# A change to a kernel

A Trainium2 kernel in Tile. Each change is traced through the code before it is run; then its result is given, and at the end why.

## The inputs

From the reference program:

~~~python
kernel_name = 'mk_adaln_d1_jaxref_r4_51b11c'
_drawn_inputs = setup_inputs
def setup_inputs(seed: int=0):
    np.random.seed(seed)
    _w = jnp.asarray
    def _L0_attn_setup():
        import jax, jax.numpy as jnp
        import numpy as np
        EMBED_DIM = 256
        NUM_HEADS = 16
        HEAD_DIM = EMBED_DIM // NUM_HEADS
        key = jax.random.key(seed)
        k1, k2, k3, k4 = jax.random.split(key, 4)
        B, S, D = (2, 512, EMBED_DIM)
        x = jax.random.normal(k1, (B, S, D), dtype=jnp.float32)
        xpos = jax.random.randint(k2, (B, S), 0, 512, dtype=jnp.int32)
        qkv_w = jax.random.normal(k3, (3 * D, D), dtype=jnp.float32) * D ** (-0.5)
        proj_w = jax.random.normal(k4, (D, D), dtype=jnp.float32) * D ** (-0.5)
        proj_b = jnp.zeros((D,), dtype=jnp.float32)
        return {'x': x, 'xpos': xpos, 'qkv_w': qkv_w, 'proj_w': proj_w, 'proj_b': proj_b}
    _L0_attn_in = _L0_attn_setup()
    def _L0_ffn_setup():
        import jax, jax.numpy as jnp
        import numpy as np
        B, T, D, H, R, N = (16, 256, 256, 64, 64, 8)
        key = jax.random.key(seed)
        ks = jax.random.split(key, 8)
        s = lambda k, shape, fan: jax.random.normal(k, shape, jnp.float32) / np.sqrt(fan)
        return {'x': jax.random.normal(ks[0], (B, T, D), jnp.float32), 'W_base': s(ks[1], (D, D), D), 'b_base': jnp.zeros((D,), jnp.float32), 'W_enc': s(ks[2], (N, D, H), D), 'b_enc': jnp.zeros((N, H), jnp.float32), 'W_dec': s(ks[3], (N, H, D), H), 'b_dec': jnp.zeros((N, D), jnp.float32), 'W_down': s(ks[4], (N, D, R), D), 'b_down': jnp.zeros((N, R), jnp.float32), 'W_up': s(ks[5], (N, R, D), R), 'b_up': jnp.zeros((N, D), jnp.float32), 'connected_idx': jnp.arange(N, dtype=jnp.int32)}
    _L0_ffn_in = _L0_ffn_setup()
    _L0_c = _w((lambda *s: np.random.randn(*s).astype(np.float32) * 0.05)(4, 256))
    _L0_wmod = _w((lambda *s: np.random.randn(*s).astype(np.float32) * 0.05)(256, 6 * 256) * 256 ** (-0.5))
    _d = {'L0_attn_x': _L0_attn_in['x'], 'L0_attn_xpos': _L0_attn_in['xpos'], 'L0_attn_qkv_w': _L0_attn_in['qkv_w'], 'L0_attn_proj_w': _L0_attn_in['proj_w'], 'L0_attn_proj_b': _L0_attn_in['proj_b'], 'L0_ffn_W_base': _L0_ffn_in['W_base'], 'L0_ffn_b_base': _L0_ffn_in['b_base'], 'L0_ffn_W_enc': _L0_ffn_in['W_enc'], 'L0_ffn_b_enc': _L0_ffn_in['b_enc'], 'L0_ffn_W_dec': _L0_ffn_in['W_dec'], 'L0_ffn_b_dec': _L0_ffn_in['b_dec'], 'L0_ffn_W_down': _L0_ffn_in['W_down'], 'L0_ffn_b_down': _L0_ffn_in['b_down'], 'L0_ffn_W_up': _L0_ffn_in['W_up'], 'L0_ffn_b_up': _L0_ffn_in['b_up'], 'L0_ffn_connected_idx': _L0_ffn_in['connected_idx'], 'L0_c': _L0_c, 'L0_wmod': _L0_wmod}
    _x0 = _d['L0_attn_x']
    _d['L0_attn_x'] = jax.random.normal(jax.random.fold_in(jax.random.key(seed), 1), (4, 1024, 256), dtype=_x0.dtype)
    del _x0
    return _d
def setup_inputs(seed=0):
    import zlib
    import numpy as np
    out = dict(_drawn_inputs(seed))
    spreads = {'L0_attn_proj_b': (0.0, 0.565),
     'L0_ffn_b_base': (0.0, 0.316),
     'L0_ffn_b_enc': (0.0, 0.1),
     'L0_ffn_b_dec': (0.0, 0.1),
     'L0_ffn_b_down': (0.0, 0.472),
     'L0_ffn_b_up': (0.0, 0.343)}
    factors = {'L0_attn_qkv_w': 2.818, 'L0_attn_proj_w': 2.766}
    for name, (base, spread) in spreads.items():
        noise = np.random.default_rng([zlib.crc32(name.encode()), seed]).standard_normal(out[name].shape)
        drawn = base * np.exp(spread * noise) if base else spread * noise
        out[name] = jnp.asarray(drawn.astype(out[name].dtype))
    for name, factor in factors.items():
        out[name] = (out[name] * factor).astype(out[name].dtype)
    return out
~~~

## The kernel

This version passes the check below. Parts that the changes do not touch are left out, as marked.

~~~python
from contextlib import ExitStack
import concourse.bass as bass
import concourse.tile as tile
from concourse import mybir
from concourse.masks import make_identity
from concourse._compat import with_exitstack
F32 = mybir.dt.float32
F32R = mybir.dt.float32r
I32 = mybir.dt.int32
U32 = mybir.dt.uint32
AF = mybir.ActivationFunctionType
ALU = mybir.AluOpType
AX = mybir.AxisListType
PSUM = bass.MemoryType.PSUM
P = 128
HD = 16
HG = 4
# ... lines 18 to 42 left out
):
    nc = tc.nc
    B, S, D = x.shape
    NE, _, FH = w_enc.shape
    R = w_down.shape[2]
    NT = S // P
    NC = D // P
    NG = D // (HG * HD)
    GC = P // (HG * HD)
    NPAIR = NE // 2
    SCALE = HD ** -0.5
    HALF = 512
    NH = S // HALF
    TH = HALF // P
    cst = ctx.enter_context(tc.tile_pool(name="cst", bufs=1))
    big = ctx.enter_context(tc.tile_pool(name="big", bufs=3, space=PSUM))
    accp = ctx.enter_context(tc.tile_pool(name="accp", bufs=1, space=PSUM))
    mscp = ctx.enter_context(tc.tile_pool(name="mscp", bufs=1, space=PSUM))
    def big_tile(shape, name):
        return big.tile(shape, F32, tag="big", name=name)
    def msc_tile(shape, name):
        return mscp.tile(shape, F32, tag="msc", name=name)
# ... lines 65 to 73 left out
    mean_w = cst.tile([P, P], F32, name="mean_w")
# ... lines 75 to 110 left out
    wdec = cst.tile([P, NPAIR, D], F32, name="wdec")
    fbias = cst.tile([P, NE * NC + NPAIR], F32, name="fbias")
    bdec_of = lambda e, c: fbias[:, e * NC + c : e * NC + c + 1]
    benc_of = lambda pr: fbias[:, NE * NC + pr : NE * NC + pr + 1]
# ... lines 115 to 124 left out
    with tc.tile_pool(name="stage", bufs=1) as stage:
# ... lines 126 to 159 left out
        for o in range(3 * NC):
            pt = big_tile([P, NC, P], f"pt_{o}")
# ... lines 162 to 178 left out
        for o in range(NC):
            pt = big_tile([P, NC, P], f"pp_{o}")
            for c in range(NC):
                nc.tensor.transpose(pt[:, c, :], pn[:, o, c * P : (c + 1) * P], ident)
            nc.vector.tensor_copy(wproj[:, :, o * P : (o + 1) * P], pt)
        for b in range(B):
            pg = big_tile([P, 2, D], f"pg_{b}")
            for n, m in enumerate((2, 5)):
# ... lines 187 to 194 left out
            sg = stage.tile([P, 2, D], F32, tag="sg", name=f"sg_{b}", bufs=2)
            nc.vector.tensor_scalar(sg, pg, 0.0, 2.0, ALU.is_ge, ALU.mult)
            ab = stage.tile([P, 2, D], F32, tag="ab", name=f"ab_{b}", bufs=2)
            nc.vector.tensor_scalar_add(sg, sg, -1.0)
            nc.vector.tensor_tensor(ab, pg, sg, ALU.mult)
            nc.vector.scalar_tensor_tensor(ab, ab, 0.25, sg, ALU.max, ALU.mult)
            nc.sync.dma_start(gates[b].unsqueeze(0), ab[0:1])
        pf = big_tile([P, NE * NC + NPAIR], "pf")
        nc.tensor.transpose(pf, fb, ident[: NE * NC + NPAIR, : NE * NC + NPAIR])
        nc.vector.tensor_copy(fbias, pf)
        nc.vector.tensor_copy(connf, conn_i)
        neg = stage.tile([P, NE], F32, name="neg")
        nc.vector.tensor_scalar(neg, connf, 0.0, float(NE), ALU.is_lt, ALU.mult)
        nc.vector.tensor_tensor(connf, connf, neg, ALU.add)
        nc.vector.tensor_scalar(connf, connf, 0.0, float(NE - 1), ALU.max, ALU.min)
        upper = stage.tile([P, 1], F32, name="upper")
        nc.vector.tensor_scalar(upper, part_f, float(R), float(-R), ALU.is_ge, ALU.mult)
        part_r = cst.tile([P, 1], F32, name="part_r")
        nc.vector.tensor_tensor(part_r, part_f, upper, ALU.add)
    wp = ctx.enter_context(tc.tile_pool(name="wp", bufs=2))
    st = ctx.enter_context(tc.tile_pool(name="st", bufs=3))
    FULL = 0.86
    later = []
    def defer(steps, f):
        later.append([steps, f])
    def tick():
        for entry in list(later):
            entry[0] -= 1
# ... lines 223 to 232 stand in the diff
        s = {}
        def stats(t):
            if t == 0:
                s["mv"] = st.tile([P, TH, 2], F32, tag="mv", name=f"mv_{name}")
            bs = st.tile([P, 6], F32, tag="bs", name=f"bs_{name}_{t}")
            nc.vector.bn_stats(bs, src_of(t))
            nc.vector.bn_aggr(s["mv"][:, t, :], bs)
        def spread():
            ve = st.tile([P, TH], F32, tag="ve", name=f"ve_{name}")
            nc.vector.tensor_scalar_add(ve, s["mv"][:, :, 1], EPS)
            s["rstd"] = st.tile([P, TH], F32, tag="rstd", name=f"rstd_{name}")
            nc.gpsimd.tensor_tensor(s["rstd"], ve, neghalf, ALU.pow)
            s["xh"] = wp.tile([P, TH, D], F32, tag="half", name=f"xh_{name}", bufs=3)
        def centre(t):
            eng = nc.vector if last else nc.gpsimd
            eng.tensor_scalar(
                s["xh"][:, t, :],
                src_of(t),
                s["mv"][:, t, 0:1],
                s["rstd"][:, t : t + 1],
                ALU.subtract,
# ... lines 254 to 260 stand in the diff
                dst_of()[:, c, half * HALF : (half + 1) * HALF],
                pt.rearrange("p t q -> p (t q)"),
                AF.Identity,
# ... lines 264 to 278 stand in the diff
                CA,
                b,
# ... lines 281 to 291 stand in the diff
        def part(n, which, h, c, s={}):
            hT = hT_of[b]
            key = (which, b, ch)
            hs = slice(h * HALF, (h + 1) * HALF)
            if c == 0:
                if h == 0:
                    full[key] = wp.tile(
                        [P, S], F32, tag=f"{which}full", name=f"{which}full_{b}_{ch}", bufs=1
                    )
                    split[key] = wp.tile(
                        [P, 2, S], F32R, tag=f"{which}hl", name=f"{which}hl_{b}_{ch}", bufs=1
                    )
                s[key, h] = msc_tile([P, HALF], f"p{which}_{b}_{ch}_{h}")
            pq = s[key, h]
            nc.tensor.matmul(
                pq,
                wqkv[:, c, n * D + ch * P : n * D + (ch + 1) * P],
                hT[:, c, hs],
                start=(c == 0),
                stop=(c == NC - 1),
            )
            if c == NC - 1:
                fu, hl = full[key], split[key]
                nc.scalar.copy(fu[:, hs], pq)
                nc.gpsimd.tensor_copy(hl[:, 0, hs], fu[:, hs])
                nc.gpsimd.tensor_tensor(
                    hl[:, 1, hs], fu[:, hs], hl[:, 0, hs].bitcast(F32), ALU.subtract
                )
        return [
            ("D", FULL, [lambda n=n, w=w, h=h, c=c: part(n, w, h, c) for c in range(NC)])
            for n, w in enumerate("qk")
            for h in range(NH)
        ]
    def v_all(b):
        def part(u, t, s={}):
            hT = hT_of[b]
            if t == 0:
                s[b, u] = msc_tile([P, 2, D], f"pvp_{b}_{u}")
            pv = s[b, u]
            t0 = (2 * u + t) * P
            for c in range(NC):
                nc.tensor.matmul(
                    pv[:, t, :],
                    hT[:, c, t0 : t0 + P],
                    wqkv[:, c, 2 * D : 3 * D],
                    start=(c == 0),
                    stop=(c == NC - 1),
                )
            if t == 1:
                for g in range(NG):
                    va = vaug[(b * NG + g) % NV]
                    nc.vector.tensor_copy(
                        va[:, 2 * u : 2 * u + 2, :, 0::2],
                        pv[:, :, g * HG * HD : (g + 1) * HG * HD].rearrange(
                            "p t (j e) -> p t j e", e=HD
                        ),
                    )
        return [("D", FULL, [lambda u=u, t=t: part(u, t) for t in range(2)]) for u in range(NT // 2)]
    duos = {}
    def expand(b, g, i):
        ch, r0 = g // GC, (g % GC) * HG * HD
        for which, order in (("q", (0, 0, 1, 1)), ("k", (0, 1, 0, 1))):
            hl = split[which, b, ch]
            t = wp.tile([P, S], F32R, tag=f"{which}64", name=f"{which}64_{b}_{g}_{i}", bufs=3)
            r = slice(r0 + 2 * i * HD, r0 + (2 * i + 2) * HD)
            for n, part in sorted(enumerate(order), key=lambda x: x[1]):
                nc.sync.dma_start(t[n::4, :].bitcast(F32), hl[r, part, :].bitcast(F32))
            duos[which, b, g, i] = t
    def strips(b, g):
        ch, r0 = g // GC, (g % GC) * HG * HD
        for which, tiles in (("k", ks), ("q", qs)):
            nc.sync.dma_start(
                tiles[(b * NG + g) % 2][0::2, :], full[which, b, ch][r0 : r0 + HG * HD, :]
            )
    aT_of = {}
    urgent = []
    def row_max(b, g):
        n = (b * NG + g) % 2
        mx = st.tile([P, NH, HG, NT], F32, tag="mx", name=f"mx_{b}_{g}", bufs=2)
        def to_row():
            pm = msc_tile([P, P], f"pmx_{b}_{g}")
            nc.tensor.transpose(pm, mpad[n], ident)
            mrow = st.tile([HG * NT, P], F32, tag="mrow", name=f"mrow_{b}_{g}", bufs=2)
            nc.vector.tensor_copy(mrow, pm[: HG * NT, :])
            nc.sync.dma_start(mdram[n].rearrange("j (t c) -> (j t) c", c=P), mrow)
            defer(1, lambda: nc.sync.dma_start(qs[n][1::STRIP, :], mdram[n]))
        for i in range(2):
            q, k = duos["q", b, g, i], duos["k", b, g, i]
            for qt in range(NT):
                for h in range(NH):
                    ps = big_tile([P, 2, HALF], f"ps_{b}_{g}_{qt}_{h}_{i}")
                    for a in range(2):
                        r = slice(a * DUO, (a + 1) * DUO)
                        nc.tensor.matmul(
                            ps[:, a, :],
                            q[r, qt * P : (qt + 1) * P],
                            k[r, h * HALF : (h + 1) * HALF],
# ... lines 389 to 391 left out
                    nc.vector.tensor_reduce(
                        mx[:, h, 2 * i : 2 * i + 2, qt], ps, AX.X, ALU.max, negate=True
                    )
                    if i == 1 and qt == NT - 1 and h == NH - 1:
                        nc.vector.tensor_tensor(
                            mpad[n][:, : HG * NT].rearrange("p (j t) -> p j t", t=NT),
                            mx[:, 0],
# ... lines 399 to 405 stand in the diff
        few = [GC * HG * HALF // P, P]
        rs = st.tile([P, few[0]], F32, tag="rs", name=f"rs_{b}_{ch}_{h}", bufs=2)
        nc.sync.dma_start(rs, sdram[n].rearrange("j (a c) -> (j a) c", c=few[0]))
        def flip():
            nc.vector.reciprocal(rs, rs)
            nc.sync.dma_start(rdram[n].rearrange("j (a c) -> (j a) c", c=few[0]), rs)
        def back():
            su = wp.tile([P, HALF], F32, tag="su", name=f"su_{b}_{ch}_{h}", bufs=1)
            nc.sync.dma_start(su, rdram[n].unsqueeze(1).to_broadcast([GC * HG, HD, HALF]))
            defer(1, lambda: scaled(b, ch, h, su))
        defer(1, flip)
        defer(2, back)
# ... lines 418 to 423 stand in the diff
        ch, r0 = g // GC, (g % GC) * HG * HD
        acc = {}
        def weigh(h, kt, es):
            if kt == 0:
                acc[h] = accp.tile([P, HALF], F32, tag="acc", name=f"pv_{b}_{g}_{h}")
            for j in range(HG):
                nc.tensor.matmul(
                    acc[h][j * STRIP : (j + 1) * STRIP, :],
                    va[:, kt, j, :],
                    es[j // 2][:, j % 2, :],
                    start=(kt == 0),
                    stop=(kt == NT - 1),
                )
            if kt == NT - 1:
                if b not in aT_of:
                    aT_of[b] = wp.tile([P, NC, S], F32, tag="aT", name=f"aT_{b}", bufs=2)
                ou = wp.tile([P, HALF], F32, tag="ou", name=f"ou_{b}_{g}_{h}", bufs=1)
# ... lines 441 to 450 stand in the diff
                r = slice(j * STRIP, (j + 1) * STRIP)
                nc.tensor.matmul(
                    pair[j // 2][:, j % 2, :],
                    k[r, kt * P : (kt + 1) * P],
                    q[r, h * HALF : (h + 1) * HALF],
                    start=True,
                    stop=True,
                )
            es = []
            for i in range(2):
                e = wp.tile([P, 2, HALF], F32, tag="es", name=f"es_{b}_{g}_{h}_{kt}_{i}", bufs=4)
                nc.scalar.activation(e, pair[i], AF.Exp, scale=SCALE)
                es.append(e)
            return lambda: weigh(h, kt, es)
# ... lines 465 to 470 stand in the diff
            for h in range(NH):
                nc.sync.dma_start(
                    s["x"][:, h * TH : (h + 1) * TH, :], src[:, h * TH : (h + 1) * TH, :]
                )
            s["gt"] = wp.tile([P, 2, D], F32, tag="gt", name=f"gt_{b}", bufs=1)
            nc.sync.dma_start(s["gt"], gates[b].partition_broadcast(P))
        def per_chunk(t):
            return t.unsqueeze(1).to_broadcast([P, NC, D])
        def gate_proj():
            ga = s["gt"][:, 0, :]
            s["wpg"] = wp.tile([P, NC, D], F32, tag="wg", name=f"wpg_{b}", bufs=1)
            nc.gpsimd.tensor_tensor(s["wpg"], wproj, per_chunk(ga), ALU.mult)
            s["gpb"] = wp.tile([P, D], F32, tag="gxb", name=f"gpb_{b}", bufs=1)
            nc.gpsimd.tensor_tensor(s["gpb"], ga, pb, ALU.mult)
        def biased(u, what):
            xs = s["x"][:, 2 * u : 2 * u + 2, :]
# ... lines 487 to 493 stand in the diff
                    s["po"][:, t, :],
                    aT_of[b][:, c, t0 : t0 + P],
                    s["wpg"][:, c, :],
                    start=(c == 0),
                    stop=(c == NC - 1),
                )
            if t == 1:
                xs = s["x"][:, 2 * u : 2 * u + 2, :]
# ... lines 502 to 532 stand in the diff
                s["h2T"][:, c, hs],
                start=(c == 0),
# ... lines 535 to 553 stand in the diff
                two,
# ... lines 555 to 589 stand in the diff
            nc.vector.tensor_reduce(least, loss, AX.X, ALU.min)
            hit = small([P, NE], "hit")
            nc.vector.tensor_scalar(hit, loss, least, None, ALU.is_equal)
            cand = small([P, NE], "cand")
            nc.vector.scalar_tensor_tensor(cand, hit, -float(NE), iota_e, ALU.mult, ALU.add)
            first = small([P, 1], "first")
            nc.vector.tensor_reduce(first, cand, AX.X, ALU.min)
            one = small([P, NE], "one")
            nc.vector.scalar_tensor_tensor(one, cand, first, connf, ALU.is_equal, ALU.mult)
            adp = small([P, 1], "adp")
            nc.vector.tensor_reduce(adp, one, AX.X, ALU.add)
            def rows(what, mult, part, add=0.0):
                f = small([P, 1], f"{what}f")
                if part is not None:
                    nc.vector.tensor_scalar(f, adp, float(mult), part, ALU.mult, ALU.add)
                else:
                    nc.vector.tensor_scalar(f, adp, float(mult), None, ALU.mult)
                if add:
                    nc.vector.tensor_scalar_add(f, f, float(add))
# ... lines 609 to 611 left out
            def gather(dst, table, idx):
                n = table.shape[0]
# ... lines 614 to 620 left out
            s["wd"] = small([P, NC, R], "wd")
# ... lines 622 to 624 left out
            rr = rows("rr", R, part_r)
            s["bd"] = small([P, 1], "bd")
            gather(s["bd"], b_down.rearrange("n (r o) -> (n r) o", o=1), rr)
            s["wu"] = small([P, D], "wu")
# ... lines 629 to 644 stand in the diff
                    s["wd"][:, c, :],
                    s["h2T"][:, c, h * HALF : (h + 1) * HALF],
                    start=(c == 0),
                    stop=(c == NC - 1),
                )
            if c == NC - 1:
                s["mid"] = wp.tile([P, HALF], F32, tag="mid", name=f"mid_{b}", bufs=1)
                nc.scalar.activation(s["mid"], s["pmid"], AF.Relu, bias=s["bd"])
# ... lines 653 to 659 stand in the diff
            for c in range(NC):
                nc.tensor.matmul(
                    po[:, t, :], s["h2T"][:, c, t0 : t0 + P], s["wbg"][:, c, :], start=(c == 0), stop=False
                )
            nc.tensor.matmul(
                po[:, t, :],
                s["mid"][r, t0 % HALF : t0 % HALF + P],
                s["wu"][r, :],
                start=False,
                stop=True,
            )
            if t == 1:
# ... lines 672 to 705 stand in the diff
                item = self.items[self.at]
                if item[0] == "at":
                    if step < item[1]:
                        return None
                elif item[0] == "wait":
                    self.until = step + item[1]
                elif item[0] == "need":
                    if item[1] not in done:
# ... lines 714 to 719 stand in the diff
            return None
    def all_of(*streams):
        while any(s.at < len(s.items) for s in streams):
# ... lines 723 to 728 stand in the diff
                        f()
                    break
    all_of(Stream(norm_first(0)))
    all_of(Stream(qk_chunk(0, 0)))
    for i in range(2):
        expand(0, 0, i)
    strips(0, 0)
    maxima = row_max(0, 0)
    ahead = Stream(v_all(0))
    for n in range(PAIRS):
        next(maxima)
        if n == PAIRS // 2:
            expand(0, 1, 0)
        if n % 8 == 7:
            item = ahead.head(0)
            ahead.at += 1
            for f in item[2]:
# ... lines 746 to 759 stand in the diff
    while later:
# ... lines 761 to 824 stand in the diff
                    credit -= cost
                    continue
# ... lines 827 to 852 stand in the diff
    "L0_attn_proj_w",
    "L0_attn_proj_b",
    "L0_ffn_W_base",
    "L0_ffn_b_base",
# ... lines 857 to 868 left out
def kernel(**inputs):
# ... lines 870 to 872 left out
    from concourse import mybir as _mybir
    from concourse.bass_utils import run_bass_kernel_spmd as _run
    nc = _bacc.Bacc("TRN2", target_bir_lowering=False, num_devices=1)
    arrays, args = {}, []
    for name in _INS:
        a = _np.ascontiguousarray(inputs[name])
        arrays[f"in_{name}_dram"] = a
        args.append(
            nc.dram_tensor(
                f"in_{name}_dram", a.shape, _mybir.dt.from_np(a.dtype), kind="ExternalInput"
            ).ap()
        )
    shape = tuple(inputs["L0_attn_x"].shape)
    args.append(nc.dram_tensor("out_0_dram", shape, F32, kind="ExternalOutput").ap())
# ... lines 887 to 890 left out
~~~

## The check

Each version is built for the chip and then run in the instruction-level simulator with its race detector on. The run must end, and the outputs must be finite and agree with the reference within bounds. A version can fail by a data race, a semaphore race, a deadlock, NaN or inf, wrong values, a read of memory that it has not written, or a refusal by the build. The simulator fills memory that was never written with NaN and refuses most reads of bytes that still belong to an earlier tile. Tile gives a tile its slot at its first write; tiles of one tag take their slots in the order in which the code first writes them, while other ready work may be reordered; a deadlock over slots is found when the kernel is built. The race detector takes semaphore waits and drains, with what follows from them, as order. Queue order serves between TensorE's matmuls and transposes, except in the row-tile case below; on another engine it does not order a compute instruction's write after an earlier compute instruction's read, whatever the distance. It also counts as data races, when nothing orders them, two engines on one PSUM bank and 32-partition quadrant, reads included; two matmuls from different row tiles of one tiling mode into one bank and quadrant; and two Pool instructions in which different Q7 cores both read or both write the same 16 partitions, the cores being counted from each operand's start partition. A wait on an engine's compute instruction covers its earlier compute instructions. Most reads of SBUF or PSUM bytes last written under another tensor's name are refused, padding included.

## Change 1, to the kernel above

~~~diff
--- before.py
+++ after.py
@@ -223,10 +223,10 @@
             if entry[0] <= 0:
                 later.remove(entry)
                 entry[1]()
-    spare = [0]
-    def spare_tile(shape, name, two):
+    spare, over = [0], []
+    def spare_tile(shape, name):
         spare[0] += 1
-        if two and spare[0] % 2:
+        if over and spare[0] % 2:
             return accp.tile(shape, F32, tag="acc", name=name)
         return msc_tile(shape, name)
     def norm_items(src_of, dst_of, shift, scale, b, half, name, last=False):
@@ -254,7 +254,7 @@
                 ALU.mult,
             )
         def turn(c):
-            pt = spare_tile([P, TH, P], f"ptn_{name}_{c}", last)
+            pt = spare_tile([P, TH, P], f"ptn_{name}_{c}")
             for t in range(TH):
                 nc.tensor.transpose(pt[:, t, :], s["xh"][:, t, c * P : (c + 1) * P], ident)
             nc.scalar.activation(
@@ -264,15 +264,17 @@
                 bias=modc[:, shift, c, b : b + 1],
                 scale=modc[:, scale, c, b : b + 1],
             )
-        first = [("X", lambda t=t: stats(t)) for t in range(TH)] + [("X", spread)]
-        first += [("X", lambda t=t: centre(t)) for t in range(TH)]
-        return first, [("D", 0.45, [lambda c=c: turn(c)]) for c in range(NC)]
+        items = [("X", lambda t=t: stats(t)) for t in range(TH)] + [("take", "half"), ("X", spread)]
+        items += [("X", lambda t=t: centre(t)) for t in range(TH)] + [("wait", 2)]
+        items += [("D", 0.45, [lambda c=c: turn(c)]) for c in range(NC)] + [("give", "half")]
+        return items
     hT_of = {}
     def norm_first(b):
         def alloc():
             hT_of[b] = wp.tile([P, NC, S], F32, tag="hT", name=f"hT_{b}", bufs=1)
-        n = [
-            norm_items(
+        items = [("X", alloc)]
+        for half in range(NH):
+            items += norm_items(
                 lambda t, half=half: x_in[b, (half * TH + t) // 2][:, t % 2, :],
                 lambda: hT_of[b],
                 SA,
@@ -281,11 +283,6 @@
                 half,
                 f"n1_{b}_{half}",
             )
-            for half in range(NH)
-        ]
-        items = [("X", alloc)]
-        for first, turns in n:
-            items += first + [("wait", 3)] + turns
         return items
     full, split = {}, {}
     def qk_chunk(b, ch):
@@ -399,7 +396,7 @@
                             mx[:, 1],
                             ALU.min,
                         )
-                        urgent.append(("D", 0.25, [to_row]))
+                        urgent.append(("D", 0.0, [to_row]))
                     yield
     def turned(b, ch, h):
         n = ch * NH + h
@@ -418,6 +415,13 @@
     def scaled(b, ch, h, su):
         part = aT_of[b][:, ch, h * HALF : (h + 1) * HALF]
         nc.gpsimd.tensor_tensor(part, part, su, ALU.mult)
+    last_su = []
+    def scaled_last():
+        for u in range(2):
+            cols = slice(u * HALF // 2, (u + 1) * HALF // 2)
+            nc.vector.reciprocal(last_su[0][:, cols], last_su[0][:, cols])
+            part = aT_of[B - 1][:, NC - 1, (NH - 1) * HALF :][:, cols]
+            nc.vector.tensor_tensor(part, part, last_su[0][:, cols], ALU.mult)
     def step_of(b, g):
         n = b * NG + g
         q, k, va = qs[n % 2], ks[n % 2], vaug[n % NV]
@@ -441,10 +445,16 @@
                 nc.scalar.copy(ou, acc[h])
                 to = slice(r0, r0 + HG * HD)
                 nc.sync.dma_start(aT_of[b][to, ch, h * HALF : (h + 1) * HALF], ou[0::2, :])
+                if (b, ch, h) == (B - 1, NC - 1, NH - 1):
+                    if not last_su:
+                        last_su.append(wp.tile([P, HALF], F32, tag="su", name="su_last", bufs=1))
+                    nc.sync.dma_start(last_su[0][to, :], ou[1::2, :])
+                    return
                 j0 = (g % GC) * HG
                 nc.sync.dma_start(sdram[ch * NH + h][j0 : j0 + HG, :], ou[1::STRIP, :])
                 if g % GC == GC - 1:
                     defer(1, lambda: turned(b, ch, h))
+                    defer(5, lambda: done.add((b, ch, h)))
         def begin(h, kt):
             pair = [big_tile([P, 2, HALF], f"pt_{b}_{g}_{h}_{kt}_{i}") for i in range(2)]
             for j in range(HG):
@@ -465,6 +475,7 @@
         return begin
     def post(b, last=False):
         s = {}
+        parts = NH if last else 1
         def load():
             s["x"] = wp.tile([P, NT, D], F32, tag="x", name=f"x_{b}", bufs=1)
             src = x[b].rearrange("(t p) d -> p t d", p=P)
@@ -487,7 +498,7 @@
             nc.gpsimd.tensor_tensor(xs, xs, s[what].unsqueeze(1).to_broadcast([P, 2, D]), ALU.add)
         def project(u, t):
             if t == 0:
-                s["po"] = spare_tile([P, 2, D], f"ppj_{b}_{u}", last)
+                s["po"] = spare_tile([P, 2, D], f"ppj_{b}_{u}")
             t0 = (2 * u + t) * P
             for c in range(NC):
                 nc.tensor.matmul(
@@ -502,31 +513,30 @@
                 nc.vector.tensor_tensor(xs, s["po"], xs, ALU.add)
         def alloc():
             s["h2T"] = wp.tile([P, NC, S], F32, tag="h2T", name=f"h2T_{b}", bufs=1)
-            s["acc"] = st.tile([P, NE, NC], F32, tag="acc", name=f"acc_{b}", bufs=2)
-        items = [("X", load), ("X", alloc), ("wait", 1), ("X", gate_proj)]
-        items += [("X", lambda u=u: biased(u, "gpb")) for u in range(NT // 2)]
-        norm = [
-            norm_items(
-                lambda t, half=half: s["x"][:, half * TH + t, :],
+            s["acc"] = st.tile([P, NE, NC, parts], F32, tag=f"acc{parts}", name=f"acc_{b}", bufs=1)
+        def normed(half):
+            return norm_items(
+                lambda t: s["x"][:, half * TH + t, :],
                 lambda: s["h2T"],
                 SB,
                 CB,
                 b,
                 half,
                 f"n2_{b}_{half}",
-                last,
-            )
-            for half in range(NH)
-        ]
-        proj = [
-            ("D", FULL, [lambda u=u, t=t: project(u, t) for t in range(2)]) for u in range(NT // 2)
-        ]
+                last and half == NH - 1,
+            )
+        def projected(u):
+            return ("D", FULL, [lambda t=t: project(u, t) for t in range(2)])
         def encode(pr, h, c):
             hs = slice(h * HALF, (h + 1) * HALF)
             if c == 0:
-                if h == 0:
-                    s["he", pr] = wp.tile([P, S], F32, tag="half", name=f"he_{b}_{pr}", bufs=3)
-                s["ph"] = spare_tile([P, HALF], f"ph_{b}_{pr}_{h}", last)
+                if last:
+                    s["he", pr, h] = wp.tile([P, HALF], F32, tag="half", name=f"he_{b}_{pr}_{h}", bufs=3)
+                elif h == 0:
+                    he = wp.tile([P, S], F32, tag="half", name=f"he_{b}_{pr}", bufs=3)
+                    for i in range(NH):
+                        s["he", pr, i] = he[:, i * HALF : (i + 1) * HALF]
+                s["ph"] = spare_tile([P, HALF], f"ph_{b}_{pr}_{h}")
             nc.tensor.matmul(
                 s["ph"],
                 wenc[:, c, 2 * pr : 2 * pr + 2, :].rearrange("p n h -> p (n h)"),
@@ -535,19 +545,19 @@
                 stop=(c == NC - 1),
             )
             if c == NC - 1:
-                nc.scalar.activation(s["he", pr][:, hs], s["ph"], AF.Relu, bias=benc_of(pr))
+                nc.scalar.activation(s["he", pr, h], s["ph"], AF.Relu, bias=benc_of(pr))
         def enc(pr, h):
             return ("D", FULL, [lambda c=c: encode(pr, h, c) for c in range(NC)])
         def decode(pr, c, h):
             hs = slice(h * HALF, (h + 1) * HALF)
-            if h == 0:
-                s["df"] = wp.tile([P, 2, S], F32, tag="df", name=f"df_{b}_{pr}_{c}", bufs=1)
-            df, he, h2T = s["df"], s["he", pr], s["h2T"]
+            if h == 0 or last:
+                s["df"] = wp.tile([P, 2, S], F32, tag="df", name=f"df_{b}_{pr}_{c}_{h}", bufs=1)
+            df, he, h2T = s["df"], s["he", pr, h], s["h2T"]
             two = big_tile([P, 2, HALF], f"pr_{b}_{pr}_{c}_{h}")
             for i in range(2):
                 r = slice(i * FH, (i + 1) * FH)
                 nc.tensor.matmul(
-                    two[:, i, :], wdec[r, pr, c * P : (c + 1) * P], he[r, hs], start=True, stop=True
+                    two[:, i, :], wdec[r, pr, c * P : (c + 1) * P], he[r, :], start=True, stop=True
                 )
             nc.vector.tensor_tensor(
                 df[:, :, hs],
@@ -555,35 +565,24 @@
                 h2T[:, c, hs].unsqueeze(1).to_broadcast([P, 2, HALF]),
                 ALU.subtract,
             )
-            if h == NH - 1:
+            if h == NH - 1 or last:
+                part = hs if last else slice(0, S)
                 for i in range(2):
                     e = 2 * pr + i
                     nc.scalar.activation(
-                        df[:, i, :],
-                        df[:, i, :],
+                        df[:, i, part],
+                        df[:, i, part],
                         AF.Square,
                         bias=bdec_of(e, c),
-                        accum_out=s["acc"][:, e, c : c + 1],
+                        accum_out=s["acc"][:, e, c, h if last else 0 : (h if last else 0) + 1],
                     )
-        items += proj[: NT // 4] + norm[0][0] + proj[NT // 4 :] + norm[0][1]
-        items += norm[1][0] + [enc(0, 0), ("wait", 2)] + norm[1][1] + [enc(0, 1), ("done", (b, 0))]
-        for pr in range(1, NPAIR):
-            if pr > 1:
-                items.append(("need", (b, "r", pr - 2)))
-            items += [enc(pr, 0), enc(pr, 1), ("done", (b, pr))]
-        items.append(("need", (b, "r", NPAIR - 1)))
-        again = []
-        for pr in range(NPAIR):
-            again.append(("need", (b, pr)))
-            again += [
-                ("R", lambda pr=pr, c=c, h=h: decode(pr, c, h)) for c in range(NC) for h in range(NH)
-            ]
-            again.append(("done", (b, "r", pr)))
         def small(shape, what, dt=F32):
             return st.tile(shape, dt, tag=what, name=f"{what}_{b}", bufs=1)
         def choose():
-            pl = spare_tile([P, NE, NC], f"pl_{b}", last)
-            nc.tensor.matmul(pl, mean_w, s["acc"], start=True, stop=True)
+            pl = spare_tile([P, NE, NC * parts], f"pl_{b}")
+            nc.tensor.matmul(
+                pl, mean_w, s["acc"].rearrange("p e c n -> p e (c n)"), start=True, stop=True
+            )
             loss = small([P, NE], "loss")
             nc.vector.tensor_reduce(loss, pl, AX.X, ALU.add)
             least = small([P, 1], "least")
@@ -629,16 +628,18 @@
             gather(s["wu"], w_up.rearrange("n r d -> (n r) d"), rr)
             s["gbb"] = wp.tile([P, D], F32, tag="gxb", name=f"gbb_{b}", bufs=1)
             gather(s["gbb"], b_up, rows("rb", 1, None))
-        def gate_out():
+        def gate_base():
             gb = s["gt"][:, 1, :]
             s["wbg"] = wp.tile([P, NC, D], F32, tag="wg", name=f"wbg_{b}", bufs=1)
             nc.gpsimd.tensor_tensor(s["wbg"], wbase, per_chunk(gb), ALU.mult)
+        def gate_out():
+            gb = s["gt"][:, 1, :]
             nc.gpsimd.tensor_tensor(s["wu"], s["wu"], gb, ALU.mult)
             nc.gpsimd.tensor_tensor(s["gbb"], s["gbb"], bbase, ALU.add)
             nc.gpsimd.tensor_tensor(s["gbb"], s["gbb"], gb, ALU.mult)
         def narrow(c):
             if c == 0:
-                s["pmid"] = spare_tile([P, HALF], f"pmid_{b}", last)
+                s["pmid"] = spare_tile([P, HALF], f"pmid_{b}")
             for h in range(NH):
                 nc.tensor.matmul(
                     s["pmid"][h * R : (h + 1) * R, :],
@@ -653,7 +654,7 @@
         dst = out[b].rearrange("(t p) d -> p t d", p=P)
         def final(u, t):
             if t == 0:
-                s["po"] = spare_tile([P, 2, D], f"pf_{b}_{u}", last)
+                s["po"] = spare_tile([P, 2, D], f"pf_{b}_{u}")
             po = s["po"]
             t0 = (2 * u + t) * P
             r = slice(t0 // HALF * R, (t0 // HALF + 1) * R)
@@ -672,34 +673,67 @@
                 os_ = wp.tile([P, 2, D], F32, tag="os", name=f"os_{b}_{u}")
                 nc.vector.tensor_tensor(os_, po, s["x"][:, 2 * u : 2 * u + 2, :], ALU.add)
                 nc.sync.dma_start(dst[:, 2 * u : 2 * u + 2, :], os_)
-        items += [("D", 0.1, [choose]), ("X", gate_out)]
-        items += [("X", lambda u=u: biased(u, "gbb")) for u in range(NT // 2)]
-        items += [("wait", 1), ("D", FULL, [lambda c=c: narrow(c) for c in range(NC)]), ("wait", 1)]
-        items += [
+        def rec(pr, h):
+            return [("R", lambda c=c: decode(pr, c, h)) for c in range(NC)]
+        main = [("need", (b - 1, "end")), ("X", load), ("X", alloc), ("wait", 1), ("X", gate_proj)]
+        main += [("X", lambda u=u: biased(u, "gpb")) for u in range(NT // 2)]
+        for h in range(NH):
+            main += [("need", (b, ch, h)) for ch in range(NC)]
+            main += [projected(u) for u in range(h * NT // 4, (h + 1) * NT // 4)] + [("done", (b, "p", h))]
+        main.append(("X", gate_base))
+        norms = [[("need", (b, "p", h))] + normed(h) + [("done", (b, "n", h))] for h in range(NH)]
+        encs, recs = [], []
+        if last:
+            for h in range(NH):
+                encs.append(("need", (b, "n", h)))
+                for pr in range(NPAIR):
+                    encs += [("take", "half"), enc(pr, h), ("done", (b, pr, "e", h))]
+                    recs += [("need", (b, pr, "e", h))] + rec(pr, h) + [("give", "half")]
+        else:
+            encs += [("need", (b, "n", 0)), ("take", "half"), enc(0, 0), ("need", (b, "n", 1)), enc(0, 1)]
+            encs.append(("done", (b, 0, "e")))
+            for pr in range(1, NPAIR):
+                encs += [("take", "half"), enc(pr, 0), enc(pr, 1), ("done", (b, pr, "e"))]
+            for pr in range(NPAIR):
+                recs.append(("need", (b, pr, "e")))
+                recs += [("R", lambda pr=pr, c=c, h=h: decode(pr, c, h)) for c in range(NC) for h in range(NH)]
+                recs.append(("give", "half"))
+        recs.append(("done", (b, "r")))
+        tail = [("need", (b, "r")), ("D", 0.1, [choose]), ("X", gate_out)]
+        tail += [("X", lambda u=u: biased(u, "gbb")) for u in range(NT // 2)]
+        tail += [("wait", 1), ("D", FULL, [lambda c=c: narrow(c) for c in range(NC)]), ("wait", 1)]
+        tail += [
             ("D", 1.3, [lambda u=u, t=t: final(u, t) for t in range(2)]) for u in range(NT // 2)
         ]
-        return again, items
+        tail.append(("done", (b, "end")))
+        return [main] + norms + [encs, recs, tail]
     STEPS = NH * NT
-    LEAD = 3
+    BATCH = NG * STEPS
+    LEAD = 4
     PAIRS = 2 * NH * NT
     groups = [(b, g) for b in range(B) for g in range(NG)]
-    done = set()
+    parts = [(b, g, h) for b, g in groups for h in range(NH)]
+    parts[-3], parts[-2] = parts[-2], parts[-3]
+    first_step = {}
+    for n, (b, g, h) in enumerate(parts):
+        first_step.setdefault((b, g), n * NT)
+    done = {(-1, "end")}
+    held = {"half": 3}
     class Stream:
-        def __init__(self, items):
-            self.items, self.at, self.until = items, 0, 0
+        def __init__(self, items, by=0):
+            self.items, self.at, self.until, self.by = items, 0, 0, by
             self.parts = []
-        def begun(self):
-            return sum(cost for cost, _ in self.parts)
-        def cost(self):
-            rest = self.items[self.at :]
-            return self.begun() + sum(i[1] * len(i[2]) if i[0] == "D" else FULL * (i[0] == "R") for i in rest)
         def pace(self, step):
-            most, due = 0.0, self.begun()
+            most, due = 0.0, sum(cost for cost, _ in self.parts)
             for item in self.items[self.at :]:
                 if item[0] == "D":
                     due += item[1] * len(item[2])
+                elif item[0] == "R":
+                    due += FULL
                 elif item[0] == "by":
                     most = max(most, due / max(1, item[1] - step))
+            if self.by:
+                most = max(most, due / max(1, self.by - step))
             return most
         def head(self, step):
             while self.at < len(self.items) and step >= self.until:
@@ -714,6 +748,12 @@
                         return None
                 elif item[0] == "done":
                     done.add(item[1])
+                elif item[0] == "take":
+                    if not held[item[1]]:
+                        return None
+                    held[item[1]] -= 1
+                elif item[0] == "give":
+                    held[item[1]] += 1
                 elif item[0] != "by":
                     return item
                 self.at += 1
@@ -723,6 +763,7 @@
             for s in streams:
                 s.until = 0
                 item = s.head(10**9)
+                s.until = 0
                 if item is not None:
                     s.at += 1
                     for f in item[2] if item[0] == "D" else [item[1]]:
@@ -746,14 +787,18 @@
                 f()
     expand(0, 1, 1)
     def all_maxima():
-        for b, g in groups:
-            if (b, g) == (0, 0):
-                yield from maxima
-            else:
-                yield from row_max(b, g)
+        yield from maxima
+        for b, g in groups[1:]:
+            yield from row_max(b, g)
     def wanted(k):
-        n = min(2 * (k + 1) + 2 * LEAD, PAIRS * (k + 1) // (STEPS - LEAD))
-        return min(n, PAIRS * (len(groups) - 1))
+        ends = [(0, 0)] + [
+            (first_step[bg] - LEAD, PAIRS * (n + 1)) for n, bg in enumerate(groups[1:])
+        ]
+        del ends[-2]
+        for (k0, n0), (k1, n1) in zip(ends, ends[1:]):
+            if k < k1:
+                return n0 + (n1 - n0) * (k + 1 - k0) // (k1 - k0)
+        return ends[-1][1]
     scores = all_maxima()
     given = 0
     all_of(Stream(list(urgent)))
@@ -761,64 +806,71 @@
         tick()
     def fixed(b):
         moves, work = [], []
-        def after(g):
-            i = b * NG + g + 2
-            return groups[i] if i < len(groups) else None
+        k0 = b * BATCH
         def moved(g, i):
-            return ("X", lambda: expand(*after(g), i))
-        work += qk_chunk(b, 1) + [("by", 9), ("wait", 1), moved(0, 0), moved(0, 1)]
-        moves += [("at", STEPS), moved(1, 0), ("at", STEPS + 6), moved(1, 1)] if after(1) else []
+            return ("X", lambda: expand(*groups[b * NG + g + 2], i))
+        work += [("at", k0)] + qk_chunk(b, 1) + [("by", k0 + 8), ("wait", 1), moved(0, 0), moved(0, 1)]
+        moves += [("at", k0 + STEPS), moved(1, 0), ("at", k0 + STEPS + 6), moved(1, 1)]
         if b + 1 < B:
             def load():
                 for u in range(NT // 2):
                     x_in[b + 1, u] = load_two(b + 1, u)
-            work += [("at", STEPS - 4), ("X", load), ("at", STEPS)] + norm_first(b + 1)
-            work += [("by", 2 * STEPS), ("at", 2 * STEPS + 1)] + qk_chunk(b + 1, 0)
-            work += [("by", 2 * STEPS + 9), ("wait", 1), moved(2, 0), moved(2, 1)]
-            work += [("at", 3 * STEPS + 1)] + v_all(b + 1) + [("by", 4 * STEPS)]
-            moves += [("at", 3 * STEPS), moved(3, 0), ("at", 3 * STEPS + 6), moved(3, 1)]
-        return moves, work
-    RGAP = 2
-    weigh_last = None
-    for b in range(B):
-        lists = [[]] + list(fixed(b)) + (list(post(b - 1)) if b else [])
-        streams = [Stream(items) for items in lists]
-        streams[0].items = urgent
-        streams[0].at = len(urgent)
-        unit, credit, last_r = [], 0.0, -RGAP
-        for k in range(NG * STEPS):
-            g, n = divmod(k, STEPS)
-            if n == 0:
+            work += [("at", k0 + STEPS - 4), ("X", load), ("at", k0 + STEPS)] + norm_first(b + 1)
+            work += [("by", k0 + 2 * STEPS), ("at", k0 + 2 * STEPS + 1)] + qk_chunk(b + 1, 0)
+            work += [("by", k0 + 2 * STEPS + 8), ("wait", 1), moved(2, 0), moved(2, 1)]
+            work += [("at", k0 + 3 * STEPS + 1)] + v_all(b + 1) + [("by", k0 + 4 * STEPS - 2)]
+            moves += [("at", k0 + 3 * STEPS), moved(3, 0), ("at", k0 + 3 * STEPS + 6), moved(3, 1)]
+        return [moves, work]
+    with tc.manual_schedule(engines={mybir.EngineType.PE}):
+        weigh_last = None
+        now = Stream(urgent)
+        now.at = len(urgent)
+        streams = [now]
+        unit, credit, last_r = [], 0.0, 0
+        for k in range(len(parts) * NT):
+            b, g, h = parts[k // NT]
+            kt = k % NT
+            if k == first_step[b, g]:
+                n = b * NG + g
+                if n + 1 < len(groups):
+                    strips(*groups[n + 1])
+                if g == 0:
+                    streams += [Stream(items) for items in fixed(b)]
+                    if b:
+                        end = k + BATCH - (2 * STEPS + 4 if b == B - 1 else 0)
+                        streams += [Stream(items, end) for items in post(b - 1)]
+                if (b, g) == groups[-1]:
+                    ending = [Stream(items) for items in post(B - 1, last=True)]
+                    streams += ending
+            if kt == 0:
                 begin = step_of(b, g)
-                if b * NG + g + 1 < len(groups):
-                    strips(*groups[b * NG + g + 1])
-            rest = sum(s.cost() for s in streams)
-            pace = max([rest / (NG * STEPS - k)] + [s.pace(k) for s in streams])
-            credit = min(credit + pace, 2.0)
+            credit = min(credit + sum(s.pace(k) for s in streams), 2.0)
+            if k >= first_step[groups[-1]]:
+                credit = min(credit + 1.0, 2.0)
             tick()
-            weigh = begin(n // NT, n % NT)
+            weigh = begin(h, kt)
             for s in streams:
                 item = s.head(k)
-                if item is not None and item[0] == "R" and k - last_r >= RGAP:
+                if item is not None and item[0] == "R" and k - last_r >= (2 if b < B - 1 else 1):
                     s.at += 1
                     item[1]()
                     credit -= FULL
                     last_r = k
-            goal = wanted(b * NG * STEPS + k)
+            goal = wanted(k)
             half = given + (goal - given + 1) // 2
             while given < half:
-                next(scores, None)
+                next(scores)
                 given += 1
             if weigh_last is not None:
                 weigh_last()
             weigh_last = weigh
             while given < goal:
-                next(scores, None)
+                next(scores)
                 given += 1
-            free = 2
+            free = {}
             while True:
                 if unit:
-                    if credit < unit[0][0] / 2:
+                    if 0 < unit[0][0] and credit < unit[0][0] / 2 and now.at == len(urgent):
                         break
                     cost, f = unit.pop(0)
                     f()
@@ -827,26 +879,29 @@
                 took = False
                 for s in streams:
                     item = s.head(k)
-                    if item is None or item[0] == "R" or (item[0] == "X" and not free):
+                    if item is None or item[0] == "R":
                         continue
-                    s.at += 1
                     if item[0] == "X":
+                        if free.get(s, 2) == 0:
+                            continue
+                        free[s] = free.get(s, 2) - 1
                         item[1]()
-                        free -= 1
                     else:
                         unit = s.parts = [(item[1], f) for f in item[2]]
+                    s.at += 1
                     took = True
                     break
                 if not took:
                     break
         while unit:
             unit.pop(0)[1]()
+        weigh_last()
+        over.append(True)
+        while later:
+            tick()
+        scaled_last()
+        done.update((B - 1, ch, h) for ch in range(NC) for h in range(NH))
         all_of(*streams)
-    weigh_last()
-    while later:
-        tick()
-    again, items = post(B - 1, last=True)
-    all_of(Stream(items), Stream(again))
 _INS = [
     "L0_attn_x",
     "L0_attn_qkv_w",
~~~

### Trace

1. Hunks in order.
- `spare_tile` alternates PSUM tags "acc" and "msc" only once `over` is set.
- `turn`, `project`, `encode`, `choose`, `narrow` and `final` drop the `two` argument.
- `norm_items` becomes one list with take/give on "half"; `norm_first` concatenates these lists.
- `to_row` costs 0.0.
- `scaled_last` is new: it works on `su_last` (tag "su", bufs=1) and `aT`.
- `weigh` loads `su_last` from `ou[1::2]` for the last half and defers `done.add`.
- `s["acc"]` gains a `parts` axis with bufs=1; `he` and `df` become per half when `last`.
- `gate_base` is split from `gate_out` (tag "wg").
- `post` returns six streams.
- `parts[-3]` and `parts[-2]` are swapped; `LEAD` becomes 4; `wanted` is rewritten.
- One flat loop of 256 steps runs under `tc.manual_schedule` for PE.

2. Constants. B=4, S=1024, NT=8, NC=2, NG=4, GC=2, NH=2, NPAIR=4, STEPS=16, BATCH=64, PAIRS=32, 32 parts. After the swap the order ends (3,2,0) at step 224, (3,3,0) at 232, (3,2,1) at 240, (3,3,1) at 248. `weigh` runs one step late.

3. Is an index out of range in `fixed(3)`? `moved(0,·)` gives `groups[14]` and `moved(1,·)` gives `groups[15]`, out of 16 groups. `moved(2,·)` and `moved(3,·)` sit under `b + 1 < B`. All are in range.

4. Are the strips overwritten while in use? The buffer is `(b*NG+g) % 2`. `strips(3,3)` is issued at step 224 into buffer 1, whose previous user (3,1) had its last `begin` at 223. At step 232, n=15 and `n + 1 < len(groups)` is false, so buffer 0 stays intact for (3,2,1) at 240.

5. Do the maxima arrive in time? `scores` has 32-step generators for 16 groups. The prologue has already consumed the 32 yields of `maxima`, so `yield from maxima` adds none, and 15×32 = 480 remain. This agrees with `ends[-1][1]` = 480, so `next(scores)` never exhausts.
- For groups[1], the end is (12,32) and the goal at k=11 is 32. `to_row` is appended at step 11.
- A pending unit cannot hold it back, because the break needs `now.at == len(urgent)`. It runs at step 11, and the deferred load into `qs[n][1::STRIP]` fires at the tick of step 12. That is after `strips` (step 0) and before `begin` at 16.
- `del ends[-2]` removes (220,448), which leaves (204,416) to (228,480). The goal is 416 + 64(k−203)//24.
- At k=214 this gives 445 and at k=215 it gives 448. Group 14's row is therefore loaded at 216 into buffer 0, whose previous user, group 12, finished at 207.
- 480 is reached at k=227, and the load at 228 goes to buffer 1 after `strips` at 224 and before 232. Both fit.

6. Do `duos` exist before `row_max` reads them, with three slots per tag?
- Group 2 is needed from step 12. The `by` at k0+8 paces eight parts of 0.86. Credit caps at 2.0, and a part needs only half its cost. `wait 1` then releases both `expand` calls near step 8 or 9.
- `expand(g2,0)` reuses the slot of (g0,1), long finished. `expand(g2,1)` reuses the slot of (g1,0), whose reads end at yield 16, step 5.
- Group 15 is the tight case. `moved(1,0)` runs at the end of step 208, and its first read is yield 449 at step 216 (goal 450). `moved(1,1)` runs at 214 and reuses the slot of (g14,0), whose last read is yield 432, reached at step 209 (416 + 64·6//24 = 432). Its first read comes after yield 464. The order holds.

7. Is the single "msc" bank ever asked for while open? A multi-part unit is finished before another D item is taken, since `if unit:` comes first. `begin`, `row_max` and `decode` use "big", and each of those tiles is consumed within its own call. "acc" belongs to `weigh` until `over` is set, which happens after `weigh_last()`. The swap changes nothing here: `step_of` is called per part, and each `acc[h]` opens and is evacuated within one part.

8. Is `su_last` first written while an earlier "su" tile still has readers to come?
- `turned(3,1,0)`: weigh at step 240, `turned` at tick 241, `flip` at 242, `back` at 243, `scaled` at 244, `done.add` at 245.
- The first write of `su_last` is in the weigh of (3,2,1), kt=7, at step 248, with `to` = 0:64. The slot is free by then.
- The second write, rows 64:128, comes from the final `weigh_last()`. All 128 partitions are written before `scaled_last` reads them.
- No later "su" tile follows.

9. Does `ou[1::2]` hold the denominators? V goes to `va[..., 0::2]`, and the old code reads the sum at partition 1 of each strip. The new code reads partitions 1, 3, …, 31 of each strip, which requires every odd column of `vaug` to be 1. The initialisation of `vaug` is in lines left out. If every odd column is 1, row j·16+e of `su_last` matches row j·16+e of `aT`. The VectorE operands are SBUF fp32 and both start at partition 0, so they are legal.

10. Can the "half" count deadlock? Three tokens match `bufs=3`.
- `take` directly precedes `spread` or `enc`. `give` follows the last `turn` or `decode` that reads the tile.
- A skipped X item (`free` exhausted) has already passed its `take` and does not take twice.
- Non-last `encs` holds one token while waiting for (b,"n",1). `norm_first(b+1)` holds at most one more and returns it without any condition. `norms[1]` can therefore get the third.
- In last mode, `norms[1]` waits on "p",1 before taking, and `recs` gives after each pair. No cycle forms.

11. Are the bufs=1 tiles reused in order?
- `x`, `h2T`, `gt` and "acc1" follow `("need", (b-1,"end"))`.
- "wg": `gate_base` comes after the last `projected` unit has emptied.
- "gxb": `gbb` follows all `biased(u,"gpb")` calls.
- `df` in last mode writes `df[:, :, hs]`, and Square reads the same `hs`.
- "acc2" is written for e=0..7, c=0..1, h=0..1 before (b,"r") is set. `pl` is [128,8,4], and the reduce sums both halves.
- `aT` has bufs=2. `aT_b` is first written at step k0+8, and `aT_{b-2}` was projected early in batch b−1.

12. What does `post(3)` wait on? `main` needs (2,"end"). `post(2)` has `by` = 192+64−36 = 220, and its pace rises to the cap afterwards. If it finishes late, `ending` only starts later. (3,0,h) and (3,1,0) are marked one tick after `scaled`. (3,1,1) is marked only by `done.update`, after `scaled_last()`, so the h=1 projection reads a scaled `aT`. In `all_of`, the added `s.until = 0` lets a "wait" pass on the next round.

13. PSUM banks and space. The two row-tile matmuls in `decode` write `two[:, 0]` and `two[:, 1]`, which are separate 2 KiB banks. The total stays 6+1+1 = 8 banks. SBUF growth is a few bytes. What `manual_schedule` does inside the builder is not in the printed lines. The program order traced above has every producer before its consumer.

14. Weighing. No traced step leads to a certain fault. The riskiest new access is `reciprocal(last_su[0][:, cols], …)`. Its coverage is closed by the two `dma_start(last_su[0][to, :], ou[1::2, :])` calls, and its slot by `scaled` at step 244. Its values rest on the unseen `vaug` fill; zeros there would give inf. The second risk is a slot deadlock at build under fixed PE order. The forecast is a pass.

Verdict before the run: it passes the check (chance of passing: 66 in 100).

### Result

The version read memory that it had not written, or went out of bounds.

~~~text
RuntimeError: Attempt to read data for sbuf tensor he_2_0_7181 (id: 873) accessed memory that's potentially conflicting with
  - he_1_3_5817 (line 536, id: 708)
~~~

## Trying a fix

The read belongs to he_2_0_7181 (id 873); its bytes were last written as he_1_3_5817 (line 536, id 708), an older "half" tile. So part of he_2_0 is unwritten when read. Taking enc(0, 1) advances s.at at once, but its c=1 part, which holds the Relu, may stay in `unit` until credit reaches 0.43. At the next step the R scan calls head(), which passes ("done", (2, 0, "e")). decode(0, 0, 0) reads the written half and costs 0.86 credit; the change's gap of 1 for b == B-1 admits decode(0, 0, 1) one step later, before the Relu. D and X items wait for `unit`; R items do not. The mark must wait for its own stream's parts. Mending head() also covers the last mode's (b, pr, "e", h) marks; restoring gap 2 would not guarantee order.

~~~diff
--- before.py
+++ after.py
@@ -748,4 +748,6 @@
                         return None
                 elif item[0] == "done":
+                    if self.parts:
+                        return None
                     done.add(item[1])
                 elif item[0] == "take":
~~~

`unit` and `s.parts` are one list, so pop(0) empties both and the mark passes only after the Relu is issued. The inner loop drains `unit` before calling head() again, and the final drain precedes all_of, so no mark is held forever. Some decodes and takes of "half" come later, which shifts the PE order slightly. No tile or byte is added. The unseen vaug fill and a fault hidden behind this one remain the risks. Chance of passing: 80 in 100.

The patched version passed the check.

The patched version passed; it was not run on a chip. That confirms the early mark as the fault; the step and the decode were not printed. It cures the fault, since the parts are traced before the mark. A decode may be traced later than before. "stay in `unit` until credit reaches 0.43" is too strict: a pending `urgent` item also releases it. `give` can still pass early, harmlessly here: nothing in the R scan writes a "half" tile.

## Why change 1 failed

Tile orders a read only after writes traced before it, so a "done" mark must not let a reader be traced before the parts that write what it reads.

The original `head` passed markers early too. Only pacing protected it: `RGAP = 2`, and `again` was polled before `items`, so a decode saw the mark a step later. Now `encs` precedes `recs`. A chip would read the stale columns too: the losses of experts 0 and 1 would be wrong, changing the output if the minimum moves (not run).

The trace in hindsight. Step 13 is false: "The program order traced above has every producer before its consumer." No step traced `enc` to `decode`. Step 7 says "A multi-part unit is finished before another D item is taken". That holds, but it does not cover markers and R items. Step 1 omitted the R gap falling to 1 in the last batch and `encs` now preceding `recs`.

Step 10's "`give` follows the last `turn`" is also wrong in traced order, since `give` can pass while that part is pending; the patched version leaves this as it is and passes. Step 12 also credits the added `s.until = 0` in `all_of` with letting a "wait" pass on the next round; the line already there, before `s.head(10**9)`, does that. The two risks ranked in step 14, the `vaug` fill and a slot deadlock, are not faults under the check: the patched version keeps those lines.

To carry over. When a change re-paces a build-time scheduler that advances its cursor before a deferred item's parts are emitted, list every call that can pass a "done" or "give" marker while parts are pending. Then run the tightest gap by hand, from the producer's last part to the consumer's first read.
